# A change to a kernel

A Trainium2 kernel in raw Bass. Each change is traced through the code before it is run; then its result is given, and at the end why.

## The inputs

From the reference program:

~~~python
kernel_name = 'mk_gnn_resnorm_d2_gnn_r8_bf14f5'
~~~

The reference program's inputs, by name, type and shape:

~~~text
x: float32 [1250, 512]
src: int32 [21250]
dst: int32 [21250]
edge_attr_4: float32 [21250, 4]
L0_gnn_Ws_self: float32 [3, 512, 512]
L0_gnn_Ws_neigh: float32 [3, 512, 512]
L0_gnn_bs: float32 [3, 512]
L1_gnn_mesh_nfeat: float32 [40962, 512]
L1_gnn_emb_W0: float32 [4, 512]
L1_gnn_emb_b0: float32 [512]
L1_gnn_emb_W1: float32 [512, 512]
L1_gnn_emb_b1: float32 [512]
L1_gnn_emb_g: float32 [512]
L1_gnn_emb_b: float32 [512]
L1_gnn_edge_W0: float32 [1536, 512]
L1_gnn_edge_b0: float32 [512]
L1_gnn_edge_W1: float32 [512, 512]
L1_gnn_edge_b1: float32 [512]
L1_gnn_edge_g: float32 [512]
L1_gnn_edge_beta: float32 [512]
L1_gnn_node_W0: float32 [1024, 512]
L1_gnn_node_b0: float32 [512]
L1_gnn_node_W1: float32 [512, 512]
L1_gnn_node_b1: float32 [512]
L1_gnn_node_g: float32 [512]
L1_gnn_node_beta: float32 [512]
~~~

## The kernel

This version passes the check below. Parts that the changes do not touch are left out, as marked.

~~~python
from contextlib import ExitStack
import concourse.bass as bass
from concourse import mybir
F32 = mybir.dt.float32
F32R = mybir.dt.float32r
BF16 = mybir.dt.bfloat16
I32 = mybir.dt.int32
I16 = mybir.dt.int16
ALU = mybir.AluOpType
ACT = mybir.ActivationFunctionType
AX = mybir.AxisListType
ds = bass.ds
P = 128
N = 1250
E = 21250
D = 512
A4 = 4
KC = D // P
NB = 10
NPB = N // NB
EP, EC = 125, E // 125
TILES = (E + NB * P) // P
REC = 8
F_DST, F_SRC, F_DSTG, F_ATTR = 0, 1, 2, 3
STK = 32
EPS = 1e-5
SCAT = 17
GROUP = 4
GROUPS = TILES // GROUP
SQUARE_BLOCKS = (slice(0, 3), slice(1, 4), slice(2, 4), slice(0, 4, 3))
assert TILES % GROUP == 0 and EC % (2 * SCAT) == 0 and NPB * NB == N and EP * EC == E
def product(pe, out, lhs, rhs, chunks):
    for i, k in enumerate(chunks):
        pe.matmul(out, lhs[0](k), rhs[0](k), start=(i == 0), stop=False, skip_group_check=True)
        pe.matmul(out, lhs[0](k), rhs[1](k), start=False, stop=False, skip_group_check=True)
        last = pe.matmul(out, lhs[1](k), rhs[0](k), start=False, stop=(i == len(chunks) - 1),
                         skip_group_check=True)
# ... lines 38 to 40 left out
        self.engine, self.sem, self.n = engine, sem, 0
# ... lines 42 to 53 left out
        self.nc, self.at, self.end = nc, at, end
# ... lines 55 to 74 left out
def phase_a(nc, ctx, t, scratch, keep):
    sort, temp, hot, fold = (Region(nc, at, end) for at, end in (
# ... lines 77 to 79 left out
    sb, tmp, fd = named(sort), named(temp), named(fold)
    def sem(name):
        semaphores.append(nc.alloc_semaphore("a_" + name))
        return semaphores[-1]
    semaphores = []
    bank = [ctx.enter_context(nc.psum_tensor(f"a_bank{i}", [P, 512], F32)) for i in range(8)]
# ... lines 86 to 100 left out
    before, ones = sb("before", [P, P]), sb("ones", [P, P])
# ... lines 102 to 121 left out
    w_hi, w_lo, hc, ht_hi, ht_lo = ([keep[f"{n}{i}"] for i in range(2)] for n in ("w_hi", "w_lo", "hc", "ht_hi", "ht_lo"))
    bias0, u_hi, u_lo = keep["bias0"], keep["u_hi"], keep["u_lo"]
    turn_bank, self_bank, neigh_bank = bank[0:2], bank[2:4], bank[4:6]
# ... lines 125 to 133 left out
        sem(n) for n in ("centred", "turned", "turned_out", "gains_ok", "bias_mm", "cols_ok"))
# ... lines 135 to 142 left out
    copied_out = [sem(f"copied_out{b}") for b in range(3)]
    gate = [[sem(f"gate{b}_{i}") for i in range(2)] for b in range(3)]
# ... lines 145 to 151 stand in the diff
        engine.wait_ge(tables_ok, 1)
        with engine.Fori(0, TILES // 2) as i:
            bucket1 = engine.value_load(k["tile_bucket1"][0:1, ds(2 * i + u, 1)], min_val=1, max_val=NB)
            for b in range(3):
                engine.wait_ge(copied_out[b], bucket1)
                engine.sem_inc(gate[b][u], 1)
# ... lines 158 to 167 left out
    def _(sp):
# ... lines 169 to 207 left out
        sp.dma_start(w[0][:], chunked(t["L0_gnn_Ws_self"][1])).then_inc(w_next, 16)
        sp.dma_start(w[1][:], chunked(t["L0_gnn_Ws_neigh"][1])).then_inc(w_next, 16)
        sp.wait_ge(self_ok, NB)
        sp.dma_start(bias0[:], rows(t["L0_gnn_bs"][1]).broadcast_to([NPB, D])).then_inc(bias_next, 16)
        for u in range(2):
            sp.wait_ge(scattered[u], 16 * EC // 2)
        sp.dma_start(recs[:], scratch["records"].rearrange("(p t) f -> p t f", p=P)).then_inc(recs_in, 16)
# ... lines 215 to 221 stand in the diff
    def _(pool):
        pool.iota(dst_grid[:], [[1, P]], base=0, channel_multiplier=0).then_inc(pool_const, 1)
        pool.iota(src_grid[:], [[NPB, NB], [1, P]], base=0, channel_multiplier=0).then_inc(pool_const, 1)
        pool.iota(tile_no[:], [[1, TILES + 1]], base=0, channel_multiplier=0,
                  allow_small_or_imprecise_dtypes=True).then_inc(pool_const, 1)
        pool.iota(k["grid"][:], [[1, P]], base=0, channel_multiplier=0,
                  allow_small_or_imprecise_dtypes=True).then_inc(pool_const, 1)
        pool.wait_ge(dve_const, 2)
        pool.affine_select(out=k["ident"][:], in_=k["ident"][:], compare_op=ALU.not_equal, fill=1.0, base=0,
# ... lines 231 to 233 left out
        def stage(u, j, fixed):
            at = slice((2 * j + u) * SCAT, (2 * j + u + 1) * SCAT) if fixed else ds((2 * j + u) * SCAT, SCAT)
# ... lines 236 to 255 left out
    def _(dve):
# ... lines 257 to 293 left out
        chain.after(dve.tensor_tensor_scan(out=ends[:], data0=tiles_f[:], data1=k["zeros"][:, 0:NB],
                                           initial=0.0, op0=ALU.add, op1=ALU.add))
# ... lines 296 to 306 left out
        chain.after(dve.scalar_tensor_tensor(out=row_i[:], in0=slot_lo[:], scalar=float(TILES), in1=slot_hi[:],
                                             op0=ALU.mult, op1=ALU.add))
# ... lines 309 to 316 left out
        chain.after(dve.scalar_tensor_tensor(out=tile_flag[:], in0=tile_bucket[:, :TILES], scalar=1.0, in1=tile_step[:],
                                             op0=ALU.add, op1=ALU.mult))
        dve.tensor_copy(k["tile_last"][:], tile_flag[:])
# ... lines 320 to 362 left out
        def low(n):
            u = n % 2
            dve.wait_ge(ht_hi_ok, n + 1)
            if n >= 2:
                dve.wait_ge(prod_mm, n - 1)
            dve.tensor_tensor(ht_lo[u][:, :, 0:NPB], spread(turn_bank[u]), ht_hi[u][:, :, 0:NPB].bitcast(F32),
                              ALU.subtract).then_inc(ht_lo_ok, 1)
# ... lines 370 to 373 left out
        for n in range(NB):
# ... lines 375 to 377 left out
            dve.wait_ge(prod_mm, n + 1)
            dve.tensor_tensor(h[:, n, :], self_bank[u][0:NPB, :], bias0[:], ALU.add).then_inc(self_ok, 1)
# ... lines 380 to 385 stand in the diff
        def one_hot(n, u, fixed):
            if not fixed:
                dve.wait_ge(count_mm[2], n - GROUP + 1)
            dve.tensor_scalar(hot_src[u][:], src_grid[:], field(n, F_SRC), None, ALU.is_equal)
            dve.tensor_scalar(hot_dst[u][:], dst_grid[:], field(n, F_DST), None, ALU.is_equal).then_inc(hot_ok, 1)
        for u in range(GROUP):
            one_hot(u, u, True)
        with dve.Fori(1, GROUPS) as i:
# ... lines 394 to 396 left out
    def _(act):
# ... lines 398 to 422 left out
        def mesh_copy(n, u, fixed):
# ... lines 424 to 426 left out
            act.activation(mesh_t[u][:, :, 0:NPB],
                           bank[4 + u][:].rearrange("p (k n) -> p k n", k=KC)[:, :, 0:NPB], ACT.Copy).then_inc(mesh_t_ok, 1)
# ... lines 429 to 433 left out
        def high(n):
            act.wait_ge(hc_turned, n + 1)
            if n >= 2:
                act.wait_ge(prod_mm, n - 1)
            act.activation(ht_hi[n % 2][:, :, 0:NPB], spread(turn_bank[n % 2]), ACT.Copy).then_inc(ht_hi_ok, 1)
        high(0)
        for n in range(NB):
            if n + 1 < NB:
                high(n + 1)
            if n + 2 < NB:
# ... lines 444 to 449 stand in the diff
            for b in range(3):
                lo, hi = b * 512, min((b + 1) * 512, NB * P)
                act.wait_ge(count_mm[b], done)
                last = act.activation(k["adj"][:, c, lo:hi], bank[b][:, 0:hi - lo], ACT.Copy)
                if b == 2:
                    last = act.activation(k["degree"][:, c:c + 1], bank[3][:, 0:1], ACT.Copy)
                last.then_inc(copied_out[b], 1)
    @block.tensor
    def _(pe):
# ... lines 459 to 462 left out
        pe.matmul(bank[1][:, 0:NB], ones[0:EP, :], totals[:], start=True, stop=True).then_inc(totals_mm, 1)
        pe.wait_ge(centred, 3)
        pe.matmul(bank[2][:, 0:2], ones[:], bsum[:], start=True, stop=True).then_inc(bias_mm, 1)
# ... lines 466 to 473 left out
        for i in range(2):
            for c in range(KC):
                last = pe.matmul(bank[3][:, i:i + 1], ones[:], cols[i][:, 3, c:c + 1], start=(c == 0), stop=(c == KC - 1),
                                 skip_group_check=True)
        last.then_inc(square_mm, 1)
        pe.wait_ge(gains_ok, 2)
        for j in range(NJ):
            _, left, right = matrices[j // KC]
# ... lines 482 to 488 left out
        for r in range(len(vectors)):
            _, left, right = vectors[r]
# ... lines 491 to 531 left out
        for n in range(NB):
# ... lines 533 to 541 left out
            left = (lambda c: ht_hi[u][:, c, 0:NPB], lambda c: ht_lo[u][:, c, 0:NPB])
# ... lines 543 to 550 left out
        def count(n, u, fixed):
            pe.wait_ge(hot_ok, n + 1)
            for b, blocks in enumerate((range(4), range(4, 8), range(8, NB))):
# ... lines 554 to 557 left out
                if b == 2:
                    last = pe.matmul(bank[3][:, 0:2], hot_dst[u][:], ones16[:], start=False, stop=False,
                                     skip_group_check=True)
# ... lines 561 to 568 left out
def need(engine, sem, value):
    if not isinstance(value, int) or value > 0:
        engine.wait_ge(sem, value)
def tile_of(tensor, n):
    return tensor[:, n, :] if isinstance(n, int) else tensor[:, ds(n, 1), :].rearrange("p a b -> p (a b)")
def node_rows(matrix, n):
    return matrix[n * NPB:(n + 1) * NPB, :] if isinstance(n, int) else matrix[ds(n * NPB, NPB), :]
LAYERS = 3
EXACT = 4096
def phase_b(nc, ctx, t, scratch, keep):
    sb_at = Region(nc, SORT_AT, FOLD_AT)
    def sb(name, shape, dt=F32):
        return sb_at("b_" + name, shape, dt)
    def sem(name):
        return ctx.enter_context(nc.semaphore("b_" + name))
    bank = [ctx.enter_context(nc.psum_tensor(f"b_bank{i}", [P, 512], F32)) for i in range(8)]
    turn_bank, self_bank, neigh_bank, sum_bank = bank[0:2], bank[2:4], bank[4:6], bank[6:8]
    k = keep
    h, w, u_hi, u_lo = k["h"], [k["w0"], k["w1"]], k["u_hi"], k["u_lo"]
    w_hi, w_lo, hc, ht_hi, ht_lo = ([k[f"{n}{i}"] for i in range(2)] for n in ("w_hi", "w_lo", "hc", "ht_hi", "ht_lo"))
# ... lines 589 to 598 left out
    moments = [sb(f"moments{i}", [NPB, 2]) for i in range(2)]
    dev = [sb(f"dev{i}", [NPB, 2]) for i in range(2)]
# ... lines 601 to 607 stand in the diff
    a_hi_ok, a_lo_ok, sum_mm, mixed_ok, h_ok = (sem(n) for n in ("a_hi_ok", "a_lo_ok", "sum_mm", "mixed_ok", "h_ok"))
    x_in = [sem(f"x_in{i}") for i in range(2)]
# ... lines 610 to 613 left out
    products = [(t["L0_gnn_Ws_self"][q], t["L0_gnn_Ws_neigh"][q]) for q in range(1, LAYERS)]
    products.append((t["L1_gnn_node_W0"][0:D, :], t["L1_gnn_edge_W0"][2 * D:3 * D, :]))
    LAST = LAYERS - 1
# ... lines 617 to 619 left out
        return b[:].rearrange("p (k n) -> p k n", k=KC)[:, :, 0:NPB]
    block = ctx.enter_context(nc.Block())
# ... lines 622 to 628 stand in the diff
            if r < LAST:
                sp.dma_start(bias[0][:], rows(t["L0_gnn_bs"][r + 1]).broadcast_to([NPB, D])).then_inc(bias_in, 16)
# ... lines 631 to 648 left out
        for u in range(2):
            sp.wait_ge(x1_stored[u], 16 * NB // 2)
# ... lines 651 to 665 stand in the diff
            pool.tensor_tensor(dev[i % 2][:, 1:2], dev[i % 2][:, 0:1], k["half"][0:NPB, :], ALU.pow).then_inc(dev_ok, 1)
    @block.vector
    def _(dve):
        def own_counts(n):
            own = k["adj"][0:NPB, n, :]
            dve.tensor_tensor(own, own, k["adj"][0:NPB, n - 1, :], ALU.subtract).then_inc(counts_ok, 1)
        def low(r, i):
# ... lines 673 to 675 left out
            dve.tensor_tensor(ht_lo[u][:, :, 0:NPB], spread(turn_bank[u]), ht_hi[u][:, :, 0:NPB].bitcast(F32),
                              ALU.subtract).then_inc(ht_lo_ok, 1)
# ... lines 678 to 689 left out
        def normalise(first):
            pair = (first, first + 1)
            for i in pair:
                dve.wait_ge(x_in[i % 2], (i // 2) * 16 + 16)
                dve.wait_ge(mixed_ok, NB * LAST + i + 1)
                dve.tensor_tensor(mixed[i % 2][:], mixed[i % 2][:], x[i % 2][:], ALU.add).then_inc(res_ok, 1)
# ... lines 696 to 698 left out
            for i in pair:
# ... lines 700 to 702 left out
            for i in pair:
                dve.wait_ge(moments_ok, i + 1)
                dve.tensor_scalar(dev[i % 2][:, 0:1], moments[i % 2][:, 1:2], EPS, None, ALU.add).then_inc(var_ok, 1)
            for i in pair:
# ... lines 707 to 712 stand in the diff
                dve.tensor_tensor(bias[1][:], bias[1][:], bias2[:], ALU.add).then_inc(bias_ok, 1)
                dve.wait_ge(bias_ok, 1)
            for i in range(NB):
# ... lines 716 to 718 left out
                dve.wait_ge(prod_mm, g + 1)
                if r < LAST:
                    dve.tensor_tensor(h[:, n, :], self_bank[u][0:NPB, :], bias[0][:], ALU.add).then_inc(self_ok, 1)
                    dve.wait_ge(u_hi_ok, g + 1)
                    dve.tensor_tensor(u_lo[:, n, :], neigh_bank[u][0:NPB, :], u_hi[:, n, :].bitcast(F32),
                                      ALU.subtract).then_inc(u_lo_ok, 1)
# ... lines 725 to 745 left out
        for q in range(LAYERS):
            rest(q, 0)
            for i in range(NB):
# ... lines 749 to 751 left out
                    rest(q, i + 1)
# ... lines 753 to 758 stand in the diff
    @block.scalar
    def _(act):
        def copy_h(r, i):
            g = NB * r + i
            act.wait_ge(h_ok, g + 1)
            need(act, turned, g - 1)
            act.activation(hc[i % 2][:], h[:, node(i), :], ACT.Copy).then_inc(hc_ok, 1)
        def convert(q, i):
# ... lines 767 to 771 left out
            act.activation(a_hi[i % 2][:], k["adj"][0:NPB, node(i), :], ACT.Copy).then_inc(a_hi_ok, 1)
        def high(r, i):
# ... lines 774 to 776 left out
            act.activation(ht_hi[u][:, :, 0:NPB], spread(turn_bank[u]), ACT.Copy).then_inc(ht_hi_ok, 1)
        for q in range(LAYERS):
            convert(q, 0)
            for i in range(NB):
# ... lines 781 to 785 left out
                    high(q, 0)
# ... lines 787 to 792 stand in the diff
                    high(q, i + 1)
                if i + 2 < NB:
                    copy_h(q, i + 2)
                if q < LAST:
                    act.wait_ge(prod_mm, g + 1)
                    act.activation(u_hi[:, node(i), :], neigh_bank[i % 2][0:NPB, :], ACT.Copy).then_inc(u_hi_ok, 1)
    @block.tensor
    def _(pe):
        def turn(r, i):
            g, u = NB * r + i, i % 2
            pe.wait_ge(hc_ok, g + 1)
            need(pe, ht_lo_ok, g - 1)
            for c in range(KC):
                last = pe.transpose(turn_bank[u][:, c * P:c * P + NPB], hc[u][:, c * P:(c + 1) * P], k["ident"][0:NPB, 0:NPB])
            last.then_inc(turned, 1)
        def multiply(r, i):
            g, u = NB * r + i, i % 2
            if i + 1 < NB:
# ... lines 811 to 817 stand in the diff
            for b, j in ((self_bank, 0), (neigh_bank, 1)):
                last = product(pe, b[u][0:NPB, :], left, (lambda c: w_hi[j][:, c, :], lambda c: w_lo[j][:, c, :]), range(KC))
            last.then_inc(prod_mm, 1)
        def add_up(q, i, inexact):
            g, u = NB * q + i, i % 2
            pe.wait_ge(a_hi_ok, g + 1)
            need(pe, mixed_ok, g - 1)
# ... lines 825 to 847 left out
def phase_c(nc, ctx, t, scratch, keep):
    def sb(name, shape, dt=F32):
        return ctx.enter_context(nc.sbuf_tensor("c_" + name, shape, dt))
    def sem(name):
# ... lines 852 to 876 stand in the diff
    var = [sb(f"var{i}", [P, 4]) for i in range(4)]
    dev = [sb(f"dev{i}", [P, 4]) for i in range(4)]
    dev_parts = [sb(f"dev_parts{i}", [P, 8], F32R) for i in range(4)]
    with ExitStack() as early:
        def sb_early(name, shape, dt=F32):
            return early.enter_context(nc.sbuf_tensor("c_" + name, shape, dt))
        staging = [sb_early(f"staging{i}", [P, KC, D]) for i in range(3)]
        w0_f, w0_hi, w0_lo = sb_early("w0_f", [A4 + 1, D]), sb_early("w0_hi", [A4 + 1, D], F32R), sb_early("w0_lo", [A4 + 1, D], F32R)
# ... lines 885 to 894 left out
    opened, next_in = sem("opened"), sem("next_in")
# ... lines 896 to 902 stand in the diff
    var1_set, edge_set, var2_set = sem("var1_set"), sem("edge_set"), sem("var2_set")
    src_in = [sem(f"src_in{i}") for i in range(4)]
    dst_rows_in = [sem(f"dst_in{i}") for i in range(4)]
# ... lines 906 to 912 stand in the diff
                step(v, v, u)
        with engine.Fori(1, GROUPS // 2 - 1) as i:
            for v in range(2):
                for u in range(GROUP):
                    step(2 * i + v, v, u)
# ... lines 918 to 927 stand in the diff
        sp.dma_start(w0_f[0:A4, :], t["L1_gnn_emb_W0"]).then_inc(small_in, 16)
        sp.dma_start(w0_f[A4:A4 + 1, :], rows(t["L1_gnn_emb_b0"])).then_inc(small_in, 16)
        sp.dma_start(staging[0][:], chunked(scratch[mats[0]])).then_inc(mat_in[0], 16)
        sp.wait_ge(placed, 16 * 3 * GROUP)
# ... lines 932 to 940 left out
    def _(pool):
# ... lines 942 to 971 left out
            pool.tensor_tensor(dev[u][:, 1:2], var[u][:, 3:4], k["half"][:], ALU.pow).then_inc(dev2_ok, 1)
# ... lines 973 to 981 left out
        def step(i, v, u):
            n = GROUP * i + u
            if exists(n + 3):
                gather(n + 3, (u + 3) % 4)
            pool.wait_ge(bound1_ok, n + 1)
            pool.tensor_tensor(dev[u][:, 0:1], var[u][:, 2:3], k["half"][:], ALU.pow).then_inc(dev1_ok, 1)
            if exists(n + 2):
                gather_onto(n + 2, (u + 2) % 4)
            if exists(n - 1):
                deviation2(n - 1, (u - 1) % 4)
            if u == GROUP - 2 and exists(n + 2 * GROUP):
                build_stack(i + 2)
# ... lines 994 to 1001 left out
        deviation2(TILES - 1, 3)
    @block.vector
    def _(dve):
# ... lines 1005 to 1008 left out
        for u in range(4):
# ... lines 1010 to 1018 stand in the diff
        dve.tensor_tensor(w0_lo[:], w0_f[:], w0_hi[:].bitcast(F32), ALU.subtract).then_inc(rows_split, 1)
        def split(i):
# ... lines 1021 to 1029 stand in the diff
            dve.scalar_tensor_tensor(out=rh_lo[u % 2][:], in0=h[u % 2][:], scalar=dev[u][:, 1:2], in1=rh_hi[u % 2][:].bitcast(F32),
                                     op0=ALU.mult, op1=ALU.subtract).then_inc(rh_lo_ok, 1)
            dve.tensor_scalar(hot[u][:], k["grid"][:], at(dst_in, n), None, ALU.is_equal).then_inc(hot_ok, 1)
        def leave(n):
# ... lines 1034 to 1048 stand in the diff
                                     ALU.mult, ALU.add, var[u][:, 1:2]).then_inc(var2_ok, 1)
            dve.wait_ge(var2_ok, n + 1)
            dve.tensor_scalar(var[u][:, 3:4], var[u][:, 1:2], EPS, None, ALU.max).then_inc(bound2_ok, 1)
        def low_ht(n, u):
            dve.wait_ge(ht_hi_ok, n + 1)
            need(dve, var2_mm, n - 1)
            dve.tensor_tensor(ht_lo[u % 2][:], turn_bank[:].rearrange("p (k n) -> p k n", k=KC), ht_hi[u % 2][:].bitcast(F32),
# ... lines 1056 to 1075 stand in the diff
            dve.wait_ge(edge_mm, n + 1)
            dve.wait_ge(dst_rows_in[u], (n - u) * 4 + 16)
            dve.scalar_tensor_tensor(out=from_src[u][:], in0=edge_bank[:], scalar=dev[u][:, 0:1], in1=from_src[u][:],
                                     op0=ALU.mult, op1=ALU.add).then_inc(z_ok, 1)
            if exists(n - 1):
                variance2(n - 1, (u - 1) % 4)
        split(0)
# ... lines 1083 to 1121 stand in the diff
            act.activation(rh_hi[u % 2][:], h[u % 2][:], ACT.Copy, scale=dev[u][:, 1:2]).then_inc(rh_hi_ok, 1)
        def high_ht(n, u):
            act.wait_ge(h_turned, n + 1)
            need(act, var2_mm, n - 1)
            act.activation(ht_hi[u % 2][:], turn_bank[:].rearrange("p (k n) -> p k n", k=KC), ACT.Copy).then_inc(ht_hi_ok, 1)
        def bias_into(bank, m, bank_set):
# ... lines 1128 to 1152 stand in the diff
            act.activation(h[u % 2][:], from_src[u][:], ACT.Silu).then_inc(h_ok, 1)
            if exists(n + 1):
                bias_into(edge_bank, 1, edge_set)
        def matrix(i):
            act.wait_ge(mat_in[i], 16)
            act.activation(m_hi[i][:], staging[i][:], ACT.Copy).then_inc(mat_hi_ok, 1)
        matrix(0)
        turn_out(0, 0)
# ... lines 1161 to 1169 left out
        last = TILES - 1
        act.wait_ge(var2_ok, last)
        bias_into(var2_bank, 2, var2_set)
        high_ht(last, 3)
# ... lines 1174 to 1176 left out
    def _(pe):
        def turn_stack(g):
            pe.wait_ge(stack_ok, g + 1)
# ... lines 1180 to 1192 stand in the diff
                to, high, low = (b.rearrange("p (k n) -> p k n", k=KC)[:, part, :] for b in (out[:], m_hi[m][:, c, :], m_lo[m][:, c, :]))
                pe.matmul(to, left[0][:, c, :], high, start=False, stop=False, skip_group_check=True)
                pe.matmul(to, left[0][:, c, :], low, start=False, stop=False, skip_group_check=True)
                last = pe.matmul(to, left[1][:, c, :], high, start=False, stop=(c == KC - 1), skip_group_check=True)
            return last
# ... lines 1198 to 1203 stand in the diff
        def variance2(n, u):
            if isinstance(n, int) and n == 0:
# ... lines 1206 to 1208 left out
            square(var2_bank, (ht_hi[u % 2], ht_lo[u % 2]), 2).then_inc(var2_mm, 1)
        def sums(n, u):
            pe.wait_ge(rp_lo_ok, n + 1)
            pe.wait_ge(hot_ok, n + 1)
            pe.wait_ge(parts_ok, n + 1)
# ... lines 1214 to 1233 stand in the diff
                pe.wait_ge(attr_t_ok, i + 2)
            if exists(n - 1):
                turn_h(n - 1, (u - 1) % 4)
            pe.wait_ge(edge_set, n + 1)
# ... lines 1238 to 1244 stand in the diff
            last.then_inc(edge_mm, 1)
            if u == 1 and exists(n + GROUP):
                if exists(n - 1):
                    pe.wait_ge(ht_lo_ok, n)
                turn_stack(i + 1)
            if exists(n - 1):
                variance2(n - 1, (u - 1) % 4)
# ... lines 1252 to 1258 stand in the diff
        pe.wait_ge(placed, 16 * 3 * GROUP)
        turn_stack(0)
        pe.wait_ge(attr_t_ok, 1)
        features(0, 0, 0)
        feature_rows(0, 0, 0)
        steps(pe, step)
        last = TILES - 1
# ... lines 1266 to 1269 left out
def phase_d(nc, ctx, t, scratch, keep, out_dram):
    def sb(name, shape, dt=F32):
        return ctx.enter_context(nc.sbuf_tensor("d_" + name, shape, dt))
    def sem(name):
        return ctx.enter_context(nc.semaphore("d_" + name))
    def psum(name):
        return ctx.enter_context(nc.psum_tensor("d_" + name, [P, 512], F32))
    turn_bank = [psum(f"turn_bank{i}") for i in range(2)]
# ... lines 1278 to 1292 left out
    hidden = [sb(f"hidden{i}", [NPB, D]) for i in range(2)]
# ... lines 1294 to 1304 left out
        sem(n) for n in ("hidden_mm", "own_ok", "hidden_ok", "hidden_turned", "nt_hi_ok", "nt_lo_ok", "node_mm"))
    doubled, x2_ok, y_ok, y_step, var_ok, dev_ok, final_ok = (
        sem(n) for n in ("doubled", "x2_ok", "y_ok", "y_step", "var_ok", "dev_ok", "final_ok"))
# ... lines 1308 to 1318 left out
        for at in (0, 32, 64):
# ... lines 1320 to 1343 left out
        pool.tensor_copy(r_hi[:], k["sum_r"][0:NPB, :, :]).then_inc(r_step, 1)
# ... lines 1345 to 1347 left out
        pool.tensor_tensor(r_pad[:, :, 64:72], k["sum_r"][0:NPB, :, :], r_hi[:].bitcast(F32),
                           ALU.subtract).then_inc(r_step, 1)
# ... lines 1350 to 1361 left out
            pool.tensor_tensor(dev[norm][:, 1:2], dev[norm][:, 0:1], k["half"][0:NPB, :], ALU.pow).then_inc(dev_ok, 1)
# ... lines 1363 to 1367 left out
    def _(dve):
# ... lines 1369 to 1413 left out
        def split(i):
            dve.wait_ge(mat_hi_ok, i + 1)
            dve.tensor_tensor(m_lo[i][:], m_f[i][:], m_hi[i][:].bitcast(F32), ALU.subtract).then_inc(mat_ok, 1)
# ... lines 1417 to 1481 left out
    def _(pe):
# ... lines 1483 to 1502 left out
        def second(n):
# ... lines 1504 to 1511 left out
            for c in range(KC):
                pe.matmul(out, nt_hi[:, c, 0:NPB], m_hi[2][:, c, :], start=False, stop=False, skip_group_check=True)
                pe.matmul(out, nt_hi[:, c, 0:NPB], m_lo[2][:, c, :], start=False, stop=False, skip_group_check=True)
                last = pe.matmul(out, nt_lo[:, c, 0:NPB], m_hi[2][:, c, :], start=False, stop=(c == KC - 1),
                                 skip_group_check=True)
            last.then_inc(node_mm, 1)
        def half(n, j):
# ... lines 1519 to 1530 left out
        for n in range(NB):
# ... lines 1532 to 1540 left out
            pe.matmul(hidden_bank[n % 2][0:NPB, :], r_t[n % 2][:], rows_r[:, 0, :], start=False, stop=True,
                      skip_group_check=True).then_inc(hidden_mm, 1)
# ... lines 1543 to 1552 left out
        "tile_last": ([P, TILES], I32), "tile_bucket1": ([P, TILES], I32),
# ... lines 1554 to 1558 left out
def build(nc, t, outs):
    with ExitStack() as whole:
        scratch = {n: nc.dram_tensor("s_" + n, list(s), F32, kind="Internal").ap() for n, s in SCRATCH.items()}
        keep = {n: whole.enter_context(nc.sbuf_tensor("k_" + n, s, d)) for n, (s, d) in KEEP.items()}
        with ExitStack() as both:
            keep.update({n: both.enter_context(nc.sbuf_tensor("k_" + n, s, d)) for n, (s, d) in KEEP_AB.items()})
# ... lines 1565 to 1568 left out
        keep.update({n: whole.enter_context(nc.sbuf_tensor("k_" + n, s, d)) for n, (s, d) in KEEP_CD.items()})
# ... lines 1570 to 1592 left out
~~~

## The check

Each version is built for the chip and then run in the instruction-level simulator with its race detector on. The run must end, and the outputs must be finite and agree with the reference within bounds. A version can fail by a data race, a semaphore race, a deadlock, NaN or inf, wrong values, a read of memory that it has not written, or a refusal by the build. The simulator fills memory that was never written with NaN and refuses most reads of bytes that still belong to an earlier tile. The race detector takes semaphore waits and drains, with what follows from them, as order. Queue order serves between TensorE's matmuls and transposes, except in the row-tile case below; on another engine it does not order a compute instruction's write after an earlier compute instruction's read, whatever the distance. It also counts as data races, when nothing orders them, two engines on one PSUM bank and 32-partition quadrant, reads included; two matmuls from different row tiles of one tiling mode into one bank and quadrant; and two Pool instructions in which different Q7 cores both read or both write the same 16 partitions, the cores being counted from each operand's start partition. A wait on an engine's compute instruction covers its earlier compute instructions. Most reads of SBUF or PSUM bytes last written under another tensor's name are refused, padding included.

## Change 1, to the kernel above

~~~diff
--- before.py
+++ after.py
@@ -145,7 +145,7 @@
     bias_in, w_hi_ok, w_lo_ok, hc_ok, hc_turned, ht_hi_ok, ht_lo_ok = (
         sem(n) for n in ("bias_in", "w_hi_ok", "w_lo_ok", "hc_ok", "hc_turned", "ht_hi_ok", "ht_lo_ok"))
     prod_mm, self_ok, u_hi_ok, u_lo_ok = (sem(n) for n in ("prod_mm", "self_ok", "u_hi_ok", "u_lo_ok"))
-    w_next, bias_next = sem("w_next"), sem("bias_next")
+    w_next, bias_next, w_next_hi, w_next_lo = (sem(n) for n in ("w_next", "bias_next", "w_next_hi", "w_next_lo"))
     def spread(b):
         return b[:].rearrange("p (k n) -> p k n", k=KC)[:, :, 0:NPB]
     def open_gates(engine, u):
@@ -215,7 +215,6 @@
         for u in range(2):
             sp.wait_ge(job_out[u], 16 * (NJ // 2) + 16 * ((len(vectors) + 1 - u) // 2))
             sp.wait_ge(mesh_stored[u], 16 * NB // 2)
-        sp.wait_ge(w_next, 32)
         sp.wait_ge(bias_next, 16)
         open_gates(sp, 0)
     @block.gpsimd
@@ -380,6 +379,9 @@
             dve.wait_ge(u_hi_ok, n + 1)
             dve.tensor_tensor(u_lo[:, n, :], neigh_bank[u][0:NPB, :], u_hi[:, n, :].bitcast(F32),
                               ALU.subtract).then_inc(u_lo_ok, 1)
+        for i in range(2):
+            dve.wait_ge(w_next_hi, i + 1)
+            dve.tensor_tensor(w_lo[i][:], w[i][:], w_hi[i][:].bitcast(F32), ALU.subtract).then_inc(w_next_lo, 1)
         dve.wait_ge(recs_in, 16)
         def field(n, f):
             return recs[:, n, f:f + 1] if isinstance(n, int) else recs[:, ds(n, 1), f:f + 1].rearrange("p a b -> p (a b)")
@@ -444,6 +446,9 @@
                 copy_h(n + 2)
             act.wait_ge(prod_mm, n + 1)
             act.activation(u_hi[:, n, :], neigh_bank[n % 2][0:NPB, :], ACT.Copy).then_inc(u_hi_ok, 1)
+        act.wait_ge(w_next, 32)
+        for i in range(2):
+            act.activation(w_hi[i][:], w[i][:], ACT.Copy).then_inc(w_next_hi, 1)
         act.wait_ge(tables_ok, 1)
         for c in range(NB):
             done = act.value_load(k["bucket_end"][0:1, c:c + 1], min_val=1, max_val=TILES) if c < NB - 1 else TILES
@@ -601,7 +606,7 @@
     w_in, bias_in, bias_ok = sem("w_in"), sem("bias_in"), sem("bias_ok")
     counts_ok, degree_ok = sem("counts_ok"), sem("degree_ok")
     many_ok, many_mm, many_read = sem("many_ok"), sem("many_mm"), sem("many_read")
-    w_split, split_step = sem("w_split"), sem("split_step")
+    w_hi_ok, w_split = sem("w_hi_ok"), sem("w_split")
     hc_ok, turned, ht_hi_ok, ht_lo_ok, prod_mm = (
         sem(n) for n in ("hc_ok", "turned", "ht_hi_ok", "ht_lo_ok", "prod_mm"))
     self_ok, u_hi_ok, u_lo_ok = sem("self_ok"), sem("u_hi_ok"), sem("u_lo_ok")
@@ -622,7 +627,8 @@
     @block.sync
     def _(sp):
         for r in range(1, LAYERS):
-            sp.wait_ge(w_split, r)
+            if r > 1:
+                sp.wait_ge(w_split, 2 * r - 2)
             for i in range(2):
                 sp.dma_start(w[i][:], chunked(products[r][i])).then_inc(w_in, 16)
             sp.wait_ge(self_ok, NB * r)
@@ -651,15 +657,6 @@
             sp.wait_ge(stored[u], 32 * NB // 2)
     @block.gpsimd
     def _(pool):
-        for r in range(LAYERS):
-            if r:
-                pool.wait_ge(w_in, 32 * r)
-                pool.wait_ge(prod_mm, NB * r)
-            for i in range(2):
-                pool.tensor_copy(w_hi[i][:], w[i][:]).then_inc(split_step, 1)
-            pool.wait_ge(split_step, 2 * r + 2)
-            pool.tensor_tensor(w_lo[0][:], w[0][:], w_hi[0][:].bitcast(F32), ALU.subtract)
-            pool.tensor_tensor(w_lo[1][:], w[1][:], w_hi[1][:].bitcast(F32), ALU.subtract).then_inc(w_split, 1)
         for i in range(NB):
             pool.wait_ge(var_ok, i + 1)
             pool.sem_inc(tick, 1)
@@ -707,6 +704,9 @@
                 dve.wait_ge(dev_ok, i + 1)
                 dve.tensor_scalar(h[:, node(i), :], mixed[i % 2][:], moments[i % 2][:, 0:1], dev[i % 2][:, 1:2],
                                   ALU.subtract, ALU.mult).then_inc(h_ok, 1)
+        def split(r, j):
+            dve.wait_ge(w_hi_ok, 2 * r - 1 + j)
+            dve.tensor_tensor(w_lo[j][:], w[j][:], w_hi[j][:].bitcast(F32), ALU.subtract).then_inc(w_split, 1)
         def multiply(r):
             dve.wait_ge(bias_in, 16 * r if r < LAST else 16 * (r + 2))
             if r == LAST:
@@ -753,6 +753,8 @@
                 else:
                     low(q, 0)
                 mix(q, i)
+                if q and i in (2, 4):
+                    split(q, i // 2 - 1)
                 if q == LAST and i % 2:
                     normalise(i - 1)
             multiply(q)
@@ -787,6 +789,11 @@
                 if q < LAST:
                     act.wait_ge(mixed_ok, NB * q + i + 1)
                     act.activation(h[:, node(i), :], mixed[i % 2][:], ACT.Relu).then_inc(h_ok, 1)
+                if q and i in (1, 3):
+                    act.wait_ge(w_in, 32 * q)
+                    act.wait_ge(prod_mm, NB * q)
+                    j = i // 2
+                    act.activation(w_hi[j][:], w[j][:], ACT.Copy).then_inc(w_hi_ok, 1)
             for i in range(NB):
                 g = NB * q + i
                 if i + 1 < NB:
@@ -811,7 +818,7 @@
                 turn(r, i + 1)
             pe.wait_ge(ht_lo_ok, g + 1)
             if i == 0:
-                pe.wait_ge(w_split, r + 1)
+                need(pe, w_split, 2 * r)
             need(pe, self_ok, g - 1)
             need(pe, u_lo_ok, g - 1)
             left = (lambda c: ht_hi[u][:, c, 0:NPB], lambda c: ht_lo[u][:, c, 0:NPB])
@@ -852,25 +859,28 @@
         return ctx.enter_context(nc.semaphore("c_" + name))
     def psum(name, width=512):
         return ctx.enter_context(nc.psum_tensor("c_" + name, [P, 512], F32))
-    feat_bank, var1_bank, edge_bank, turn_bank, var2_bank = (
-        psum(n) for n in ("feat_bank", "var1_bank", "edge_bank", "turn_bank", "var2_bank"))
-    sum_p_bank, sum_h_bank, sum_r_bank = psum("sum_p_bank"), psum("sum_h_bank"), psum("sum_r_bank")
+    feat_bank = [psum(f"feat_bank{i}") for i in range(2)]
+    var1_bank, edge_bank, turn_bank, var2_bank = (
+        psum(n) for n in ("var1_bank", "edge_bank", "turn_bank", "var2_bank"))
+    sum_p_bank, sum_h_bank = psum("sum_p_bank"), psum("sum_h_bank")
+    tile_r = turn_bank[:, P:P + 8]
     mats = ("square1", "fold_edge", "square2")
     biases = ("lin1", "fold_edge_b", "lin2")
     m_hi = [sb(f"m_hi{i}", [P, KC, D], F32R) for i in range(3)]
     m_lo = [sb(f"m_lo{i}", [P, KC, D], F32R) for i in range(3)]
     bias = sb("bias", [P, 3, D])
-    w0 = [sb(f"w0_{u}", [P, D], F32R) for u in range(GROUP)]
+    w0 = sb("w0", [P, D], F32R)
     zeros16 = sb("zeros16", [P, 512], BF16)
     attr_hi = sb("attr_hi", [P, GROUP, A4], F32R)
     stack = sb("stack", [P, GROUP, STK])
-    attr_t = [sb(f"attr_t{i}", [P, P], F32R) for i in range(2)]
+    attr_t = [sb(f"attr_t{i}", [P, GROUP * P], F32R) for i in range(2)]
+    fresh, sum_now = sb("fresh", [P, TILES]), sb("sum_now", [P, 8])
     at_nodes = [sb(f"at_nodes{i}", [P, 2], I32) for i in range(4)]
     node_at = sb("node_at", [P, TILES, 2], I32)
     dst_in = sb("dst_in", [P, TILES])
     from_src = [sb(f"from_src{i}", [P, D]) for i in range(4)]
-    pt_f = [sb(f"pt_f{i}", [P, KC, P]) for i in range(2)]
-    pt_hi = [sb(f"pt_hi{i}", [P, KC, P], F32R) for i in range(2)]
+    pt_f = sb("pt_f", [P, KC, 2 * P])
+    pt_hi = [sb(f"pt_hi{i}", [P, KC, 2 * P], F32R) for i in range(2)]
     pt_lo = [sb(f"pt_lo{i}", [P, KC, P], F32R) for i in range(2)]
     p = [sb(f"p{i}", [P, D]) for i in range(2)]
     hot = [sb(f"hot{i}", [P, P], F32R) for i in range(4)]
@@ -896,7 +906,7 @@
     parts_hi_ok, parts_ok = sem("parts_hi_ok"), sem("parts_ok")
     rows_split, placed, set_up, tick, w0_zero = sem("rows_split"), sem("placed"), sem("set_up"), sem("tick"), sem("w0_zero")
     attr_hi_ok, stack_ok, stack_turned, attr_t_ok = (sem(n) for n in ("attr_hi_ok", "stack_ok", "stack_turned", "attr_t_ok"))
-    pt_mm, p_mm, pt_hi_ok, pt_f_ok, p_ok, pt_lo_ok = (sem(n) for n in ("pt_mm", "p_mm", "pt_hi_ok", "pt_f_ok", "p_ok", "pt_lo_ok"))
+    pt_mm, p_mm, pt_f_ok, p_ok, pt_lo_ok = (sem(n) for n in ("pt_mm", "p_mm", "pt_f_ok", "p_ok", "pt_lo_ok"))
     var1_mm, var1_ok, bound1_ok, dev1_ok = (sem(n) for n in ("var1_mm", "var1_ok", "bound1_ok", "dev1_ok"))
     at_ok, edge_mm, z_ok, h_ok = (sem(n) for n in ("at_ok", "edge_mm", "z_ok", "h_ok"))
     bias_in = sem("bias_in")
@@ -906,7 +916,7 @@
     h_turned, ht_hi_ok, ht_lo_ok = sem("h_turned"), sem("ht_hi_ok"), sem("ht_lo_ok")
     var2_mm, var2_ok, bound2_ok, dev2_ok = (sem(n) for n in ("var2_mm", "var2_ok", "bound2_ok", "dev2_ok"))
     rp_hi_ok, rp_lo_ok, rh_hi_ok, rh_lo_ok, hot_ok = (sem(n) for n in ("rp_hi_ok", "rp_lo_ok", "rh_hi_ok", "rh_lo_ok", "hot_ok"))
-    sums_mm, sums_read, sums_left = sem("sums_mm"), sem("sums_read"), sem("sums_left")
+    sums_mm, sums_read, sums_left, sum_now_ok = sem("sums_mm"), sem("sums_read"), sem("sums_left"), sem("sum_now_ok")
     def steps(engine, step):
         for v in range(2):
             for u in range(GROUP):
@@ -918,10 +928,20 @@
         for v in range(2):
             for u in range(GROUP):
                 step(GROUPS - 2 + v, v, u)
+    def short_steps(engine, step):
+        for u in range(GROUP):
+            step(0, 0, u)
+        with engine.Fori(1, GROUPS - 1) as i:
+            for u in range(GROUP):
+                step(i, 0, u)
+        for u in range(GROUP):
+            step(GROUPS - 1, 0, u)
     def at(tensor, n, width=1):
         return tensor[:, n:n + width] if isinstance(n, int) else tensor[:, ds(n, width)]
     def exists(n):
         return not isinstance(n, int) or 0 <= n < TILES
+    def pair_part(pair, u):
+        return pair[:, :, (u % 2) * P:(u % 2 + 1) * P]
     block = ctx.enter_context(nc.Block())
     @block.sync
     def _(sp):
@@ -1010,9 +1030,13 @@
             dve.memset(dev[u][:, 2:3], 1.0)
             dve.memset(dev[u][:, 3:4], 0.0)
         dve.memset(zeros16[:], 0.0)
-        for u in range(GROUP):
-            dve.memset(w0[u][:].bitcast(F32), 0.0).then_inc(w0_zero, 1)
-        dve.wait_ge(w0_zero, GROUP)
+        dve.memset(w0[:].bitcast(F32), 0.0).then_inc(w0_zero, 1)
+        for v in range(2):
+            dve.memset(attr_t[v][:].bitcast(F32), 0.0)
+        dve.memset(sum_now[:], 0.0)
+        dve.memset(fresh[:, 0:1], 1.0)
+        dve.tensor_scalar(fresh[:, 1:], k["tile_last"][:, 0:TILES - 1], 0.0, None, ALU.is_equal).then_inc(w0_zero, 1)
+        dve.wait_ge(w0_zero, 2)
         dve.memset(stack[:, :, A4:A4 + 1], 1.0)
         dve.memset(stack[:, :, 2 * A4 + 1:2 * A4 + 2], 1.0).then_inc(set_up, 1)
         dve.wait_ge(rows_split, 1)
@@ -1021,9 +1045,15 @@
             dve.wait_ge(mat_hi_ok, i + 1)
             dve.tensor_tensor(m_lo[i][:], staging[i][:], m_hi[i][:].bitcast(F32), ALU.subtract).then_inc(split_ok, 1)
         def low_p(n, u):
-            dve.wait_ge(pt_f_ok, n + 1)
+            dve.wait_ge(pt_f_ok, n - u % 2 + 2)
             need(dve, edge_mm, n - 1)
-            dve.tensor_tensor(pt_lo[u % 2][:], pt_f[u % 2][:], pt_hi[u % 2][:].bitcast(F32), ALU.subtract).then_inc(pt_lo_ok, 1)
+            dve.tensor_tensor(pt_lo[u % 2][:], pair_part(pt_f, u), pair_part(pt_hi[u // 2], u).bitcast(F32),
+                              ALU.subtract).then_inc(pt_lo_ok, 1)
+        def add_r(n):
+            dve.wait_ge(sums_mm, n + 1)
+            need(dve, sum_now_ok, n)
+            dve.scalar_tensor_tensor(out=sum_now[:], in0=sum_now[:], scalar=at(fresh, n), in1=tile_r,
+                                     op0=ALU.mult, op1=ALU.add).then_inc(sum_now_ok, 1)
         def low_rh(n, u):
             dve.wait_ge(rh_hi_ok, n + 1)
             need(dve, sums_mm, n - 1)
@@ -1034,15 +1064,14 @@
             last = dve.value_load(at(k["tile_last"][0:1, :], n), min_val=0, max_val=NB)
             with dve.If(last > 0):
                 b = nc.s_assert_within(last - 1, 0, NB - 1)
-                dve.wait_ge(sums_mm, n + 1)
+                dve.wait_ge(sum_now_ok, n + 1)
                 dve.sem_inc(tick, 1)
+                dve.tensor_copy(tile_of(k["sum_r"], b), sum_now[:])
                 dve.tensor_copy(tile_of(k["sum_p"], b), sum_p_bank[:])
-                dve.tensor_copy(tile_of(k["sum_h"], b), sum_h_bank[:])
-                dve.tensor_copy(tile_of(k["sum_r"], b), sum_r_bank[:, 0:8]).then_inc(sums_read, 1)
+                dve.tensor_copy(tile_of(k["sum_h"], b), sum_h_bank[:]).then_inc(sums_read, 1)
                 dve.wait_ge(sums_read, last)
                 dve.memset(sum_p_bank[:], 0.0)
-                dve.memset(sum_h_bank[:], 0.0)
-                dve.memset(sum_r_bank[:, 0:8], 0.0).then_inc(sums_left, 1)
+                dve.memset(sum_h_bank[:], 0.0).then_inc(sums_left, 1)
         def variance2(n, u):
             dve.wait_ge(var2_mm, n + 1)
             dve.tensor_tensor_reduce(var2_bank[:], var2_bank[:], h[u % 2][:], 1.0 / D, k["floor"][:, 1:2],
@@ -1056,20 +1085,22 @@
                               ALU.subtract).then_inc(ht_lo_ok, 1)
         def step(i, v, u):
             n = GROUP * i + u
+            if exists(n - 3):
+                add_r(n - 3)
             dve.wait_ge(var1_mm, n + 1)
             dve.wait_ge(p_ok, n + 1)
             dve.tensor_tensor_reduce(var1_bank[:], var1_bank[:], p[u % 2][:], 1.0 / D, k["floor"][:, 0:1],
                                      ALU.mult, ALU.add, var[u][:, 0:1]).then_inc(var1_ok, 1)
             dve.wait_ge(var1_ok, n + 1)
             dve.tensor_scalar(var[u][:, 2:3], var[u][:, 0:1], EPS, None, ALU.max).then_inc(bound1_ok, 1)
-            if exists(n - 2):
-                low_rh(n - 2, (u - 2) % 4)
             if exists(n + 1):
                 low_p(n + 1, (u + 1) % 4)
             if exists(n - 1):
                 low_ht(n - 1, (u - 1) % 4)
             if exists(n - 3):
                 leave(n - 3)
+            if exists(n - 2):
+                low_rh(n - 2, (u - 2) % 4)
             dve.wait_ge(rp_hi_ok, n + 1)
             dve.scalar_tensor_tensor(out=rp_lo[u][:], in0=p[u % 2][:], scalar=dev[u][:, 0:1], in1=rp_hi[u][:].bitcast(F32),
                                      op0=ALU.mult, op1=ALU.subtract).then_inc(rp_lo_ok, 1)
@@ -1083,39 +1114,47 @@
         low_p(0, 0)
         split(1)
         split(2)
-        steps(dve, step)
+        short_steps(dve, step)
         last = TILES - 1
+        add_r(last - 2)
         low_ht(last, 3)
         leave(last - 2)
         low_rh(last - 1, 2)
         variance2(last, 3)
+        add_r(last - 1)
         leave(last - 1)
         low_rh(last, 3)
+        add_r(last)
         leave(last)
     @block.scalar
     def _(act):
         act.wait_ge(small_in, 32)
         act.activation(w0_hi[:], w0_f[:], ACT.Copy).then_inc(rows_split, 1)
         act.wait_ge(rows_split, 2)
-        act.wait_ge(w0_zero, GROUP)
+        act.wait_ge(w0_zero, 1)
         for j in range(GROUP):
             base = STK * j
-            act.dma_start(w0[j][base:base + 5, :].bitcast(F32), w0_hi[:].bitcast(F32)).then_inc(placed, 16)
-            act.dma_start(w0[j][base + 5:base + 10, :].bitcast(F32), w0_lo[:].bitcast(F32)).then_inc(placed, 16)
-            act.dma_start(w0[j][base + 10:base + 14, :].bitcast(F32), w0_hi[0:A4, :].bitcast(F32)).then_inc(placed, 16)
+            act.dma_start(w0[base:base + 5, :].bitcast(F32), w0_hi[:].bitcast(F32)).then_inc(placed, 16)
+            act.dma_start(w0[base + 5:base + 10, :].bitcast(F32), w0_lo[:].bitcast(F32)).then_inc(placed, 16)
+            act.dma_start(w0[base + 10:base + 14, :].bitcast(F32), w0_hi[0:A4, :].bitcast(F32)).then_inc(placed, 16)
         def turn_out(g, v):
             act.wait_ge(stack_turned, g + 1)
-            act.activation(attr_t[v][:], turn_bank[:, 0:P], ACT.Copy).then_inc(attr_t_ok, 1)
+            for u in range(GROUP):
+                part = slice(STK * u, STK * (u + 1))
+                last = act.activation(attr_t[v][part, u * P:(u + 1) * P], turn_bank[part, 0:P], ACT.Copy)
+            last.then_inc(attr_t_ok, 1)
         def hidden(n, u):
-            act.wait_ge(pt_mm, n + 1)
-            need(act, pt_lo_ok, n - 1)
-            need(act, edge_mm, n - 1)
-            act.activation(pt_hi[u % 2][:], feat_bank[:].rearrange("p (k n) -> p k n", k=KC), ACT.Silu).then_inc(pt_hi_ok, 1)
-            act.activation(pt_f[u % 2][:], feat_bank[:].rearrange("p (k n) -> p k n", k=KC), ACT.Silu).then_inc(pt_f_ok, 1)
+            need(act, pt_lo_ok, n)
+            need(act, edge_mm, n - 2)
+            for b in range(2):
+                act.wait_ge(pt_mm, n + b + 1)
+                half = feat_bank[b][:].rearrange("p (k n) -> p k n", k=2)
+                act.activation(pt_hi[u // 2][:, 2 * b:2 * b + 2, :], half, ACT.Silu)
+                act.activation(pt_f[:, 2 * b:2 * b + 2, :], half, ACT.Silu).then_inc(pt_f_ok, 1)
         def hidden_rows(n, u):
             act.wait_ge(p_mm, n + 1)
             need(act, rp_lo_ok, n - 1)
-            act.activation(p[u % 2][:], feat_bank[:], ACT.Silu).then_inc(p_ok, 1)
+            act.activation(p[u % 2][:], feat_bank[0][:], ACT.Silu).then_inc(p_ok, 1)
         def high_rh(n, u):
             act.wait_ge(dev2_ok, n + 1)
             need(act, sums_mm, n - 1)
@@ -1128,25 +1167,25 @@
             act.activation(bank[:], bias[:, m, :], ACT.Copy).then_inc(bank_set, 1)
         def step(i, v, u):
             n = GROUP * i + u
+            if u == 2 and exists(n + 2):
+                need(act, sum_now_ok, n - 2)
+                turn_out(i + 1, 1 - v)
+            if u % 2 and exists(n + 1):
+                hidden(n + 1, (u + 1) % 4)
             if exists(n + 1):
-                hidden(n + 1, (u + 1) % 4)
+                hidden_rows(n + 1, (u + 1) % 4)
             if exists(n - 1):
+                high_ht(n - 1, (u - 1) % 4)
                 need(act, var2_ok, n - 1)
                 bias_into(var2_bank, 2, var2_set)
             if exists(n - 2):
                 high_rh(n - 2, (u - 2) % 4)
-            if exists(n + 1):
-                hidden_rows(n + 1, (u + 1) % 4)
-            if exists(n - 1):
-                high_ht(n - 1, (u - 1) % 4)
             if exists(n + 1):
                 act.wait_ge(var1_ok, n + 1)
                 bias_into(var1_bank, 0, var1_set)
             act.wait_ge(dev1_ok, n + 1)
             need(act, sums_mm, n - 3)
             act.activation(rp_hi[u][:], p[u % 2][:], ACT.Copy, scale=dev[u][:, 0:1]).then_inc(rp_hi_ok, 1)
-            if u == 1 and exists(n + GROUP):
-                turn_out(i + 1, 1 - v)
             act.wait_ge(z_ok, n + 1)
             need(act, rh_lo_ok, n - 1)
             need(act, h_turned, n - 1)
@@ -1180,13 +1219,18 @@
             pe.transpose(turn_bank[:, 0:P], stack[:].rearrange("p t f -> p (t f)"), k["ident"][:]).then_inc(stack_turned, 1)
         def features(n, v, u):
             need(pe, p_ok, n)
+            need(pe, pt_f_ok, n)
             for c in range(KC):
-                last = pe.matmul(feat_bank[:, c * P:(c + 1) * P], w0[u][:, c * P:(c + 1) * P], attr_t[v][:],
-                                 start=True, stop=True, skip_group_check=True)
-            last.then_inc(pt_mm, 1)
+                last = pe.matmul(feat_bank[c // 2][:, (c % 2) * 2 * P:(c % 2 + 1) * 2 * P], w0[:, c * P:(c + 1) * P],
+                                 attr_t[v][:, u * P:(u + 2) * P], start=True, stop=True, skip_group_check=True)
+                if c % 2:
+                    last.then_inc(pt_mm, 1)
         def feature_rows(n, v, u):
-            pe.wait_ge(pt_f_ok, n + 1)
-            pe.matmul(feat_bank[:], attr_t[v][:], w0[u][:], start=True, stop=True).then_inc(p_mm, 1)
+            if u % 2:
+                pe.wait_ge(p_ok, n)
+            else:
+                pe.wait_ge(pt_f_ok, n + 1)
+            pe.matmul(feat_bank[0][:], attr_t[v][:, u * P:(u + 1) * P], w0[:], start=True, stop=True).then_inc(p_mm, 1)
         def square(out, left, m):
             for c in range(KC):
                 part = SQUARE_BLOCKS[c]
@@ -1198,6 +1242,7 @@
         def turn_h(n, u):
             pe.wait_ge(h_ok, n + 1)
             need(pe, ht_lo_ok, n)
+            need(pe, sum_now_ok, n - 1)
             for c in range(KC):
                 last = pe.transpose(turn_bank[:, c * P:(c + 1) * P], h[u % 2][:, c * P:(c + 1) * P], k["ident"][:])
             last.then_inc(h_turned, 1)
@@ -1214,20 +1259,20 @@
             pe.wait_ge(sums_left, pe.value_load(at(k["tile_bucket1"][0:1, :], n), min_val=1, max_val=NB))
             for bank, part in ((sum_p_bank, rp_hi[u]), (sum_p_bank, rp_lo[u]), (sum_h_bank, rh_hi[u % 2]), (sum_h_bank, rh_lo[u % 2])):
                 pe.matmul(bank[:], hot[u][:], part[:], start=False, stop=False, skip_group_check=True)
-            pe.matmul(sum_r_bank[:, 0:8], hot[u][:], dev_parts[u][:], start=False, stop=False,
-                      skip_group_check=True).then_inc(sums_mm, 1)
+            need(pe, sum_now_ok, n)
+            pe.matmul(tile_r, hot[u][:], dev_parts[u][:], start=True, stop=True, skip_group_check=True).then_inc(sums_mm, 1)
         def step(i, v, u):
             n = GROUP * i + u
             after = 1 - v if u == GROUP - 1 else v
             if u == GROUP - 1 and exists(n + 1):
                 pe.wait_ge(attr_t_ok, i + 2)
-            if exists(n + 1):
+            if u % 2 and exists(n + 1):
                 features(n + 1, after, (u + 1) % 4)
             if isinstance(n, int) and n == 0:
                 pe.wait_ge(split_ok, 1)
             pe.wait_ge(pt_lo_ok, n + 1)
             pe.wait_ge(var1_set, n + 1)
-            square(var1_bank, (pt_hi[u % 2], pt_lo[u % 2]), 0).then_inc(var1_mm, 1)
+            square(var1_bank, (pair_part(pt_hi[u // 2], u), pt_lo[u % 2]), 0).then_inc(var1_mm, 1)
             if exists(n + 1):
                 feature_rows(n + 1, after, (u + 1) % 4)
             if u == 2 and exists(n + 2):
@@ -1238,7 +1283,7 @@
             if isinstance(n, int) and n == 0:
                 pe.wait_ge(split_ok, 2)
             for c in range(KC):
-                left = (pt_hi[u % 2][:, c, :], pt_lo[u % 2][:, c, :])
+                left = (pair_part(pt_hi[u // 2], u)[:, c, :], pt_lo[u % 2][:, c, :])
                 pe.matmul(edge_bank[:], left[0], m_hi[1][:, c, :], start=False, stop=False, skip_group_check=True)
                 pe.matmul(edge_bank[:], left[0], m_lo[1][:, c, :], start=False, stop=False, skip_group_check=True)
                 last = pe.matmul(edge_bank[:], left[1], m_hi[1][:, c, :], start=False, stop=(c == KC - 1), skip_group_check=True)
@@ -1252,7 +1297,7 @@
             if exists(n - 2):
                 sums(n - 2, (u - 2) % 4)
         pe.wait_ge(set_up, 1)
-        for bank in (sum_p_bank, sum_h_bank, sum_r_bank, var1_bank, edge_bank, var2_bank):
+        for bank in (sum_p_bank, sum_h_bank, var1_bank, edge_bank, var2_bank):
             last = pe.matmul(bank[:], zeros16[:, 0:P], zeros16[:], start=True, stop=False, skip_group_check=True)
         last.then_inc(opened, 1)
         pe.sem_inc(sums_left, 1)
~~~

### Trace

1. Hunks in order.
   - Phase A: two new semaphores. SP loses its `w_next` wait. DVE writes `w_lo[i]` and ACT writes `w_hi[i]` after the products.
   - Phase B: the Pool split is removed. ACT and DVE split inside the mix loop, and `w_split` counts 2 per round.
   - Phase C PSUM: `feat_bank` becomes two banks, `sum_r_bank` goes, and `tile_r` is `turn_bank[:, 128:136]`.
   - Phase C SBUF: one `w0`, wider `attr_t`, `pt_f`, `pt_hi`; new `fresh`, `sum_now`, and the semaphore `sum_now_ok`.
   - Phase C order: `short_steps` for DVE, `add_r`, hidden in pairs, ACT order changed, `turn_out` moved to u=2, new PE waits.

2. Phase A. ACT waits `prod_mm` 10 at n=9, so PE has finished with `w_hi`. `act.wait_ge(w_next, 32)` is the full count of two DMAs, so both loads have landed. DVE waits `w_next_hi` 1, then 2, and those increments follow the `prod_mm` wait, so overwriting `w_lo` is ordered. ACT thus covers SP's removed wait. `w_next_lo` has no reader; phase B comes after this Block ends.

3. Phase B counts. PE needs `w_split` 0, 2, 4 for r=0, 1, 2.
   - Round 0 uses phase A's `w_hi`, `w_lo`, the same `keep` names.
   - ACT at q=1: i=1 gives j=0, i=3 gives j=1, after `w_in` 32 and `prod_mm` 10. DVE waits `w_hi_ok` 1 at i=2 and 2 at i=4; for q=2, 3 and 4.
   - SP before r=2 waits `w_split` 2, so both engines have read `w`. It first waits `self_ok` 10, which round 0 supplies.
   - Can ACT block itself on `prod_mm` NB*q? The preceding round's last trip already had `act.wait_ge(prod_mm, g + 1)`, so no.

   The removed Pool waits have replacements.

4. PSUM and bytes in phase C. Banks: feat 2, var1, edge, turn, var2, sum_p, sum_h, which is 8. Per partition: `w0` −6144, `attr_t` +3072, `pt_hi` +4096, new buffers +736, `pt_f` equal; net +1760. The total cannot be formed from the printed lines.

5. Constants: TILES = 22530 // 128 = 176, GROUPS = 44. `short_steps` covers groups 0, 1..42, 43. DVE's `step` does not use `v`, so passing 0 is harmless. At i=1, u=0, n=4 and `add_r(1)` is valid; at n=3 `add_r(0)` runs.

6. Is zeroing of `attr_t` ordered before `turn_out(0, 0)`? ACT waits only `w0_zero` 1, and that increment is before the `attr_t` memsets. But `turn_out` waits `stack_turned`, from PE, which begins with `pe.wait_ge(set_up, 1)`. `set_up` comes after `dve.wait_ge(w0_zero, 2)`, whose second increment follows the memsets. That chain closes it, and also covers `fresh` and `sum_now`.

7. Block layout. `turn_out` writes partitions 32u..32u+31 at columns 128u..128u+127; the rest stays zero. `w0` holds the weights at every base 32j, so the 128-row contraction picks only block u. `features` at u=0 or 2 takes 256 columns and writes 256 columns of bank c//2: c=0,1 in bank 0, c=2,3 in bank 1. Each matmul stays in one 2 KiB bank, and `start=True` clears bits, not data, which the Trainium skill's PSUM page states, so the first half survives the second.

8. Pair counts. For pair (0,1): `pt_mm` 1, 2; ACT waits n+b+1 = 1, 2; `pt_f_ok` reaches 2. `low_p(0)` and `low_p(1)` both wait 2. For pair (4,5): `pt_mm` waits 5, 6, and `low_p(5)` waits 5−1+2 = 6.
   - `pt_f` reuse: `hidden(4)` needs `pt_lo_ok` 4, tiles 0..3.
   - `pt_hi[0]` reuse: `edge_mm` 2, tiles 0 and 1, its former pair.
   - Bank 0: `feature_rows(4)` waits `pt_f_ok` 5, the first half read; `feature_rows(5)` waits `p_ok` 5. `features(6)` waits `p_ok` 6 and `pt_f_ok` 6, so both banks are free.

9. `turn_bank` carries the sharpest question: can `tile_r` meet another engine there? Take n=5 (u=1). PE does `turn_h(4)`, edge, waits `ht_lo_ok` 5, `turn_stack(2)`, `variance2(4)`, then `sums(3)` writes columns 128:136. ACT could see `stack_turned` and read the bank while `sums(3)` writes. At ACT step 6, `need(act, sum_now_ok, n - 2)` demands 4, so `add_r(3)` is done and thus `sums(3)` too. The next PE write to the bank is `turn_h(5)` at step 6, after `pe.wait_ge(attr_t_ok, i + 2)` at u=2. No overlap.

10. `add_r(3)` read against `turn_h(5)`: `need(pe, sum_now_ok, n - 1)` with n=5 gives 4, so it is complete. ACT's `high_ht(5)` follows `h_turned` and so cannot read the bank beside `add_r(3)`. DVE's `low_ht(4)` and ACT's `high_ht(4)` against `sums(3)`: turn_stack's `ht_lo_ok` 5 covers this trip. On other trips PE's `variance2(n - 1)` uses `ht_lo` before `sums`; its wait stands in left-out lines 1206 to 1208, and the printed call order puts it first. The PE epilogue, 1266 to 1269, is also left out.

11. Values of the new sum. `fresh[n]` is 1 when `tile_last[n-1]` is 0, else 0, so `sum_now` restarts after a bucket's last tile just as the removed memset did. `tile_last` is copied over all 128 partitions. `add_r` has one PSUM tensor input, `tile_r`, and an F32 pointer scalar: legal for VectorE. Its read of its own earlier result waits `sum_now_ok` n.

12. `sum_now` write after `leave`'s copy on the same queue: is it ordered? `dve.wait_ge(sums_read, last)` waits on a later copy, which covers the `sum_r` copy before it. The sum_p reads in `leave` need `sums_mm` n+1, which `add_r(n)` already waited for on DVE.

13. Deadlock, step n odd. PE `features(n+1)` needs ACT step n−1. ACT `hidden(n+1)` follows; PE square needs `low_p(n)` from DVE step n−1; `feature_rows` needs hidden's first half; `hidden_rows` follows. PE `turn_h(n-1)` needs DVE's `add_r(n-3)`, first in DVE step n, needing `sums(n-3)` at the end of PE step n−1. That needs `leave(n-4)` and `low_rh(n-3)`, both in DVE step n−1. `low_rh(n-2)` now comes after `low_ht(n-1)`, matching ACT's `high_ht` before `high_rh`. No cycle.

14. Last trips: the DVE tail does `add_r(174-1=173)`, `low_ht(175)`, then `add_r(174)`, `leave(174)`, `low_rh(175)`, `add_r(175)`. `turn_h(175)` needs `sum_now_ok` 174, given by `add_r(173)`. `sums(175)` needs 175, given by `add_r(174)`. `turn_out` at n=174 is skipped since 176 does not exist. Consistent.

15. Weighing. No fault was found. The riskiest access is `tile_r` inside `turn_bank`, closed by `need(pe, sum_now_ok, n - 1)` in `turn_h` and `need(act, sum_now_ok, n - 2)` before `turn_out`. What remains is a bank race in the unseen tail and the unformed space total. The forecast is a pass.

Verdict before the run: it passes the check (chance of passing: 82 in 100).

### Result

The version passed the check. It also gave the right result on a Trainium2 chip.

## Why change 1 passed

A near version failed with a data race:

~~~text
PsumBankConflict: PSUM bank conflict (core 0): Activation READ(c_turn_bank) and the earlier PE WRITE(c_turn_bank) both use PSUM bank 4, partitions 0-31, and nothing orders them: the earlier instruction is PE instruction #4167 and engine Activation is only synchronized with PE instructions through #4150.
Prior Instruction I-8083 :  PE Matmult wait:S[c_sum_now_ok]>=3 out=[dt.float32@c_turn_bank_set+128:[[512, 128], [1, 8]]] in=[dt.float32r@c_dev_parts3_set:[[8, 128], [1, 8]], dt.float32r@c_hot3_set:[[128, 128], [1, 128]]] start_tensor_calc=True stop_tensor_calc=True tile_size=(128, 128) tile_position=(0, 0)  update:S[c_sums_mm]++1
[cut]
~~~

From that version to this one:

~~~diff
--- before.py
+++ after.py
@@ -1169,4 +1169,5 @@
             n = GROUP * i + u
             if u == 2 and exists(n + 2):
+                need(act, sum_now_ok, n - 2)
                 turn_out(i + 1, 1 - v)
             if u % 2 and exists(n + 1):
~~~

The easiest place to break was `tile_r`, the eight columns of `turn_bank` into which `sums` now writes. PE step n=5 issues `turn_stack(2)`, `variance2(4)`, then `sums(3)`. `stack_turned` comes from the transpose, so it says nothing of the later `tile_r` matmul. `need(act, sum_now_ok, n - 2)` at n=6 asks for 4: `add_r(3)` has run, and it had waited for `sums_mm` 4.

The near version lacks only that line. Its message names `dev_parts3`, `hot3` and a wait of `sum_now_ok` at 3, so the PE write is `sums(3)`. The ACT read is likely `turn_out(2)`, since the message does not name it. PE #4150 is likely the transpose: twelve `square` matmuls, four sums and `tile_r` make the 17 up to #4167.

The other side is closed by `pe.wait_ge(attr_t_ok, i + 2)` ahead of `turn_h(5)`.

The deciding rule, two engines on one bank and 32-partition quadrant with nothing ordering them, is in the message. The Trainium skill's PSUM page also calls this a hardware error, even at disjoint columns. The near version on a chip: not run.

The trace in hindsight. The forecast was right. Step 9 decided it: it asked whether ACT could read while `sums(3)` writes, and closed that with the very line the near version lacks. Its numbers recount: `sum_now_ok` 4 at n=6, `attr_t_ok` 3 before `turn_h(5)`. So do 176 tiles, 44 groups, eight banks and net 1760 bytes. Step 10 rested partly on left-out lines for the waits of `variance2`, and step 14 on the unseen PE tail; step 4 left the space total open. The pass settles the space total and, for the simulator, the tail. The chip result shows right values in that run.

To carry over. When a small matmul output moves into a PSUM bank that another engine already reads, check each of those reads for a wait that covers the new write too; a semaphore raised by an earlier matmul on the same queue does not.
